# A change to a kernel

A Trainium2 kernel in Tile. Each change is traced through the code before it is run; then its result is given, and at the end why.

## The inputs

From the reference program:

~~~python
kernel_name = 'mk_flamingo_gated_d1_seqx_r4_5f5b74'
~~~

The reference program's inputs, by name, type and shape:

~~~text
x: float32 [4, 512, 512]
ctx_2048: float32 [4, 1024, 512]
g_xattn: float32 [1]
g_ffn: float32 [1]
L0_xattn_Wq: float32 [512, 512]
L0_xattn_bq: float32 [512]
L0_xattn_Wkv: float32 [512, 1024]
L0_xattn_bkv: float32 [1024]
L0_xattn_Wp: float32 [512, 512]
L0_xattn_bp: float32 [512]
L0_ffn_w1: float32 [2048, 512]
L0_ffn_b1: float32 [2048]
L0_ffn_ln_g: float32 [2048]
L0_ffn_ln_b: float32 [2048]
L0_ffn_w2: float32 [512, 2048]
L0_ffn_b2: float32 [512]
~~~

## The kernel

This version passes the check below. Parts that the changes do not touch are left out, as marked.

~~~python
import math
from collections import defaultdict
from contextlib import ExitStack
from functools import partial
import concourse.bass as bass
import concourse.tile as tile
from concourse import mybir
from concourse._compat import with_exitstack
from concourse.masks import make_identity
F32 = mybir.dt.float32
BF16 = mybir.dt.bfloat16
F16 = mybir.dt.float16
I16 = mybir.dt.int16
U8 = mybir.dt.uint8
I32 = mybir.dt.int32
AF = mybir.ActivationFunctionType
ALU = mybir.AluOpType
AX = mybir.AxisListType
PSUM = bass.MemoryType.PSUM
DRAM = bass.MemoryType.DRAM
P = 128
EPS = 1e-5
MAGIC = 12582912.0
LN255 = math.log(255.0)
INT_STEP = 2.0**-24
@with_exitstack
def flamingo_kernel(
    ctx: ExitStack,
    tc: tile.TileContext,
    x: bass.AP,
    cond: bass.AP,
    g_xattn: bass.AP,
    g_ffn: bass.AP,
    wq: bass.AP,
    bq: bass.AP,
    wkv: bass.AP,
    bkv: bass.AP,
    wp: bass.AP,
    bp: bass.AP,
    w1: bass.AP,
    b1: bass.AP,
    ln_g: bass.AP,
    ln_b: bass.AP,
    w2: bass.AP,
    b2: bass.AP,
    out: bass.AP,
):
    nc = tc.nc
    x = x.flatten_outer_dims()
    cond = cond.flatten_outer_dims()
    out = out.flatten_outer_dims()
    NQ, C = x.shape
    NK = cond.shape[0]
    H, HD = 16, 32
    INNER = w1.shape[0]
    QT, KT, CC, IC = NQ // P, NK // P, C // P, INNER // P
    HPG = P // HD
    NG = H // HPG
    QSCALE = 1.0 / math.sqrt(HD)
    def row(v, width):
        return v.rearrange("(a w) -> a w", a=1).broadcast_to([P, width])
    keep = ctx.enter_context(tc.tile_pool(name="keep", bufs=1))
    dram = ctx.enter_context(tc.tile_pool(name="dram", bufs=1, space=DRAM))
    ident = keep.tile([P, P], F32, name="ident")
    make_identity(nc, ident)
    ident_b = keep.tile([P, P], BF16, name="ident_b")
    nc.vector.tensor_copy(ident_b, ident)
    ones = keep.tile([P, P], F32, name="ones")
    nc.vector.memset(ones, 1.0)
    eps = keep.tile([P, 1], F32, name="eps")
    nc.vector.memset(eps, EPS)
    c128 = keep.tile([P, 1], F32, name="c128")
    nc.vector.memset(c128, 128.0)
    ln255 = keep.tile([P, 1], F32, name="ln255")
    nc.vector.memset(ln255, LN255)
    tg1 = keep.tile([P, 1], F32, name="tg1")
    nc.sync.dma_start(tg1, row(g_xattn, 1))
    tg2 = keep.tile([P, 1], F32, name="tg2")
    nc.sync.dma_start(tg2, row(g_ffn, 1))
    nc.scalar.activation(tg1, tg1, AF.Tanh)
    nc.scalar.activation(tg2, tg2, AF.Tanh)
    sq = keep.tile([P, QT, H], F32, name="sq")
    nsq = keep.tile([P, QT, H], F32, name="nsq")
    sv = keep.tile([P, NG], F32, name="sv")
    isv = keep.tile([P, NG], F32, name="isv")
    bv = keep.tile([P, NG], F32, name="bv")
    rowsum = keep.tile([P, QT, H], F32, name="rowsum")
    KB = 512
    q4d = dram.tile([NQ, HPG * C], BF16, name="q4d")
    k4d = dram.tile([NK // HPG, HPG * C], BF16, name="k4d")
    skd = dram.tile([H, NK], F32, name="skd")
    VB = 4
    cTd = [dram.tile([P, CC, VB * P], F32, name=f"cTd{n}") for n in range(KT // VB)]
    vtd = [dram.tile([P, NK], F32, name=f"vtd{g}") for g in range(NG)]
    TG = 4
    ods = [dram.tile([C, TG * P], F32, name=f"od{n}") for n in range(QT // TG)]
    w1q = dram.tile([INNER, C], BF16, name="w1q")
    w2q = dram.tile([C, INNER], F16, name="w2q")
    ws = keep.tile([P, 2], F32, name="ws")
    iws = keep.tile([P, 2], F32, name="iws")
    def rstd_of(pool, var, scale=1.0):
        r = pool.tile([P, 1], F32, tag="rstd", name="rstd")
        nc.scalar.activation(r, var, AF.Sqrt, bias=eps, scale=scale)
        nc.vector.reciprocal(r, r)
        return r
    def stats_of(pool, t, n):
        st = pool.tile([P, n // 512, nc.vector.BN_STATS_DIM], F32, tag=f"st{n}", name="st")
        for i in range(n // 512):
            nc.vector.bn_stats(st[:, i, :], t[:, i * 512 : (i + 1) * 512])
        mv = pool.tile([P, nc.vector.BN_AGGR_DIM], F32, tag="mv", name="mv")
        nc.vector.bn_aggr(mv, st)
        return mv
    def round_to(dst, src):
        nc.vector.tensor_scalar(dst, src, MAGIC, MAGIC, ALU.add, ALU.subtract)
    NR = 9
    wp_sb = keep.tile([P, CC, C], F32, name="wp_sb")
    vecs = {}
    for name in ("bp", "b2"):
        vecs[name] = keep.tile([P, C], F32, name=f"{name}_sb")
    b1r = keep.tile([NR, INNER], BF16, name="b1r")
    def load_for_ffn(pool):
        nc.gpsimd.dma_start(wp_sb, wp.rearrange("(c p) n -> p c n", p=P))
        for name, v, tg in (("bp", bp, tg1), ("b2", b2, tg2)):
            nc.gpsimd.dma_start(vecs[name], row(v, C))
            nc.gpsimd.tensor_scalar(vecs[name], vecs[name], tg, 0.0, ALU.mult, ALU.add)
        bf = pool.tile([1, INNER], F32, tag="wt", name="bf")
        nc.gpsimd.dma_start(bf, b1.rearrange("(a w) -> a w", a=1))
        for n in range(3):
            part = pool.tile([1, INNER], BF16, tag="wi", name="part")
            nc.gpsimd.tensor_copy(part, bf)
            if n < 2:
                nc.gpsimd.tensor_tensor(bf, bf, part, ALU.subtract)
            for a in range(3):
                nc.gpsimd.dma_start(b1r[3 * a + n : 3 * a + n + 1, :], part)
    def key_tile(n):
        a, b = divmod(n, HPG)
        return (a // HPG * HPG + b) * HPG + a % HPG
    at_tile = {key_tile(n): n for n in range(KT)}
    right = partial(tc.tile_pool, side="right")
    flex = ctx.enter_context(right(name="flex", bufs=1))
    vqp = ctx.enter_context(right(name="vq", bufs=2))
    ah = ctx.enter_context(right(name="ah", bufs=2))
    fs = ctx.enter_context(tc.tile_pool(name="fs", bufs=2))
    def view(t, at, shape, dtype):
        n = math.prod(shape) * mybir.dt.size(dtype)
        v = t[:, at : at + n].bitcast(dtype)
        return v.rearrange("p (a b) -> p a b", a=shape[0]) if len(shape) == 2 else v
    KIB = 1024
    fx = flex.tile([P, 21 * KIB], U8, name="fx")
    class Ring:
        def __init__(self, *views):
            self.views, self.n = views, 0
        def next(self):
            self.n += 1
            return self.views[(self.n - 1) % len(self.views)]
    def ring(t, at, shape, dtype, n):
        size = math.prod(shape) * mybir.dt.size(dtype)
        return Ring(*(view(t, at + k * size, shape, dtype) for k in range(n)))
    vqs = {}
    heads = {}
    PIECES = 8
    def load_piece(h, n):
        if h not in heads:
            heads[h] = (
                ah.tile([P, 1, NK // HPG], BF16, name="kT"),
                ah.tile([P, NK], F32, name="skb"),
                ah.tile([P, 1, NQ], BF16, name="qT"),
            )
        kT, skb, qT = heads[h]
        if n in (2, 3):
            a = (n - 2) * NK // 2
            nc.sync.dma_start(
                skb[:, a : a + NK // 2],
                skd[h : h + 1, a : a + NK // 2].broadcast_to([P, NK // 2]),
            )
            return
        dst, src, n = (kT, k4d, n) if n < 2 else (qT, q4d, n - 4)
        a = n * KB
        nc.sync.dma_start_transpose(
            dst[:, :, a : a + KB], src[a : a + KB, h * P : (h + 1) * P]
        )
    def value_scale(g, vmx):
        nc.vector.tensor_reduce(
            sv[:, g : g + 1], vmx, AX.X, ALU.max, apply_absolute_value=True
        )
        nc.vector.tensor_scalar(
            sv[:, g : g + 1], sv[:, g : g + 1], 1.0 / 127.0, 1e-8, ALU.mult, ALU.max
        )
        nc.vector.reciprocal(isv[:, g : g + 1], sv[:, g : g + 1])
    def value_integers(vi, g, vt):
        nc.scalar.activation(vi, vt, AF.Identity, scale=isv[:, g : g + 1])
        return vi
    def values_by_key(vh, g, j, vi):
        nc.gpsimd.tensor_copy(vh, vi)
        if g not in vqs:
            vqs[g] = vqp.tile([P, KT, P], F16, name="vq")
        nc.sync.dma_start_transpose(vqs[g][:, j * VB : (j + 1) * VB, :], vh)
    def projection_step(g):
        nc.gpsimd.tensor_scalar(
            wp_sb[:, g, :], wp_sb[:, g, :], sv[:, g : g + 1], 1.0 / INT_STEP, ALU.mult, ALU.mult
        )
    def integers(pool, f, scale):
        f3 = f.rearrange("p (h d) -> p h d", d=HD)
        amax = pool.tile([P, H], F32, tag="amax", name="amax")
        nc.vector.tensor_reduce(amax, f3, AX.X, ALU.max, apply_absolute_value=True)
        nc.vector.tensor_scalar(scale, amax, 1.0 / 127.0, 1e-8, ALU.mult, ALU.max)
        inv = pool.tile([P, H], F32, tag="inv", name="inv")
        nc.vector.reciprocal(inv, scale)
        nc.vector.tensor_tensor(f3, f3, inv.unsqueeze(2).to_broadcast([P, H, HD]), ALU.mult)
    def transposed(t, psum, tT):
        pt = psum.tile([P, CC, P], F32, tag="tr", name="tr")
        for c in range(CC):
            nc.tensor.transpose(pt[:, c, :], t[:, c * P : (c + 1) * P], ident)
        nc.scalar.copy(tT, pt)
        return tT
    def values_weight(g):
        return wkv[:, C + g * P : C + (g + 1) * P].rearrange("(c p) n -> p c n", p=P)
    def heads3(ap):
        return ap.rearrange("p (h d) -> p h d", d=HD)
    with tc.tile_pool(name="pw", bufs=1) as pw, tc.tile_pool(
        name="pp", bufs=2
    ) as pp, tc.tile_pool(name="pl", bufs=3) as pl, tc.tile_pool(
        name="wr", bufs=2
    ) as wr, tc.tile_pool(name="ps", bufs=2, space=PSUM) as ps:
        WP = C // P
        wabs = pw.tile([P, 2, 2 * WP], F32, name="wabs")
        def weight_piece(n, i, mats):
            v = mats[n].rearrange("(a p) c -> p a c", p=P)
            k = v.shape[1] // WP
            return v[:, i * k : (i + 1) * k, :], k
        def piece_sum(j):
            n, i = divmod(j, WP)
            src, k = weight_piece(n, i, (w1, w2))
            wt = wr.tile([P, INNER], F32, name="wt")
            nc.scalar.dma_start(wt.rearrange("p (a c) -> p a c", a=k), src)
            for half in range(2):
                w_h = wt[:, half * INNER // 2 : (half + 1) * INNER // 2]
                at = 2 * i + half
                nc.scalar.activation(w_h, w_h, AF.Abs, accum_out=wabs[:, n, at : at + 1])
        def weight_scales():
            part = pw.tile([P, 2], F32, name="part")
            nc.vector.tensor_reduce(part, wabs, AX.X, ALU.add)
            tot = ps.tile([P, 2], F32, tag="mm", name="tot")
            nc.tensor.matmul(tot, ones, part, start=True, stop=True)
            nc.vector.tensor_scalar(ws, tot, 1.0 / (C * INNER), 1e-5, ALU.mult, ALU.max)
            nc.vector.reciprocal(iws, ws)
        def piece_ternary(j):
            n, i = divmod(j, WP)
            src, k = weight_piece(n, i, (w1, w2))
            dst, _ = weight_piece(n, i, (w1q, w2q))
            wt = wr.tile([P, INNER], F32, name="wt")
            nc.scalar.dma_start(wt.rearrange("p (a c) -> p a c", a=k), src)
            nc.gpsimd.tensor_scalar(wt, wt, iws[:, n : n + 1], MAGIC, ALU.mult, ALU.add)
            nc.gpsimd.tensor_scalar(wt, wt, -MAGIC, 1.0, ALU.add, ALU.mult)
            wi = wr.tile([P, INNER], (BF16, F16)[n], tag="wi", name="wi")
            nc.gpsimd.tensor_scalar(wi, wt, 1.0, -1.0, ALU.min, ALU.max)
            nc.scalar.dma_start(dst, wi.rearrange("p (a c) -> p a c", a=k))
        wk_sb = [pw.tile([P, C], F32, name=f"wk{c}_sb") for c in range(CC)]
        wv_sb = pw.tile([P, CC, P], F32, name="wv_sb")
        for c in range(CC):
            nc.scalar.dma_start(wk_sb[c], wkv[c * P : (c + 1) * P, :C])
        nc.scalar.dma_start(wv_sb, values_weight(0))
        bk_sb = pw.tile([P, C], F32, name="bk_sb")
        nc.gpsimd.dma_start(bk_sb, row(bkv[:C], C))
        nc.gpsimd.dma_start(bv, bkv[C:].rearrange("(g p) -> p g", p=P))
        wq_sb = pw.tile([P, CC, C], F32, name="wq_sb")
        nc.gpsimd.dma_start(wq_sb, wq.rearrange("(c p) n -> p c n", p=P))
        bq_sb = pw.tile([P, C], F32, name="bq_sb")
        nc.gpsimd.dma_start(bq_sb, row(bq, C))
        nc.vector.tensor_scalar(bq_sb, bq_sb, QSCALE, None, ALU.mult)
        def rows_by_group():
            return pp.tile([P, H, HPG, HD], BF16, name="rows4")
        skall = pw.tile([P, H, KT], F32, name="skall")
        vt = view(fx, 0, (KT // VB, VB * P), F32)
        vmx = pw.tile([P, KT // VB], F32, name="vmx")
        for t in range(KT):
            ct = pl.tile([P, C], F32, tag="in", name="ct")
            kt = key_tile(t)
            nc.sync.dma_start(ct, cond[kt * P : (kt + 1) * P, :])
            if t % VB == 0:
                cT = pp.tile([P, CC, VB * P], F32, name="cT")
            at = slice(t % VB * P, (t % VB + 1) * P)
            transposed(ct, ps, cT[:, :, at])
            kacc = ps.tile([P, C], F32, tag="mm", name="kacc")
            for c in range(CC):
                nc.tensor.matmul(
                    kacc, cT[:, c, at], wk_sb[c], start=(c == 0), stop=(c == CC - 1)
                )
            kf = pp.tile([P, C], F32, tag="f", name="kf")
            nc.vector.tensor_tensor(kf, kacc, bk_sb, ALU.add)
            integers(pp, kf, skall[:, :, kt])
            if t % HPG == 0:
                r4 = rows_by_group()
            round_to(r4[:, :, t % HPG, :], heads3(kf))
            if t % HPG == HPG - 1:
                j = t // HPG
                nc.sync.dma_start(
                    k4d[j * P : (j + 1) * P, :], r4.rearrange("p h r d -> p (h r d)")
                )
            if t % VB == VB - 1:
                j = t // VB
                nc.sync.dma_start(cTd[j], cT)
                vacc = ps.tile([P, VB * P], F32, tag="v", name="vacc")
                for c in range(CC):
                    nc.tensor.matmul(
                        vacc, wv_sb[:, c, :], cT[:, c, :], start=(c == 0), stop=(c == CC - 1)
                    )
                nc.scalar.activation(vt[:, j, :], vacc, AF.Identity, bias=bv[:, 0:1])
                nc.vector.tensor_reduce(
                    vmx[:, j : j + 1], vt[:, j, :], AX.X, ALU.max, apply_absolute_value=True
                )
            if 2 <= t < 18 and t % 2 == 0:
                piece_sum((t - 2) // 2)
            if t == 12:
                load_for_ffn(wr)
            if t == 20:
                weight_scales()
            if t >= 22 and t % 3 == 1:
                piece_ternary((t - 22) // 3)
        pt = ps.tile([P, CC, P], F32, tag="tr", name="skp")
        for c in range(CC):
            a = c * HPG
            nc.tensor.transpose(
                pt[:, c, :], skall[:, a : a + HPG, :].rearrange("p h t -> p (h t)"), ident
            )
        skT = pp.tile([P, CC, P], F32, tag="tT", name="skT")
        nc.scalar.copy(skT, pt)
        nc.sync.dma_start(skd.rearrange("(c a) (t n) -> (a t) c n", c=CC, n=P), skT)
        value_scale(0, vmx)
        for t in range(QT):
            xt = pl.tile([P, C], F32, tag="in", name="xt")
            nc.sync.dma_start(xt, x[t * P : (t + 1) * P, :])
            mv = stats_of(pp, xt, C)
            r = rstd_of(pp, mv[:, 1:2])
            xn = pp.tile([P, C], F32, name="xn")
            nc.vector.tensor_scalar(xn, xt, mv[:, 0:1], r, ALU.subtract, ALU.mult)
            xT = transposed(xn, ps, pp.tile([P, CC, P], F32, tag="tT", name="xT"))
            acc = ps.tile([P, C], F32, tag="mm", name="qacc")
            for c in range(CC):
                nc.tensor.matmul(
                    acc, xT[:, c, :], wq_sb[:, c, :], start=(c == 0), stop=(c == CC - 1)
                )
            qf = pp.tile([P, C], F32, tag="f", name="qf")
            nc.vector.scalar_tensor_tensor(qf, acc, QSCALE, bq_sb, ALU.mult, ALU.add)
            integers(pp, qf, sq[:, t, :])
            r4 = rows_by_group()
            round_to(r4[:, :, 0, :], heads3(qf))
            nc.scalar.copy(
                r4[:, :, 1:, :], r4[:, :, 0:1, :].to_broadcast([P, H, HPG - 1, HD])
            )
            nc.sync.dma_start(
                q4d[t * P : (t + 1) * P, :], r4.rearrange("p h r d -> p (h r d)")
            )
            nc.gpsimd.tensor_scalar(nsq[:, t, :], sq[:, t, :], -1.0, 0.0, ALU.mult, ALU.add)
            if t % 2 == 0:
                vi = value_integers(
                    pp.tile([P, VB * P], I16, name="vi"), 0, vt[:, t // 2, :]
                )
                values_by_key(pp.tile([P, VB * P], F16, name="vh"), 0, t // 2, vi)
            if t in (0, 4, 8, 12):
                piece_ternary(4 + t // 4)
            if 1 <= t <= 4:
                load_piece(0, t - 1)
            if t in (6, 10, 14):
                load_piece(0, 4 + (t - 6) // 4)
        load_piece(0, 7)
        projection_step(0)
    CHUNKS = ((0, 1536), (1536, 1536), (3072, 1024))
    late = partial(tc.tile_pool, reuse_waits="tile")
    asb = ctx.enter_context(late(name="as", bufs=2))
    ar = ctx.enter_context(late(name="ar", bufs=3))
    at = ctx.enter_context(late(name="at", bufs=2))
    asc = ctx.enter_context(late(name="asc", bufs=2, space=PSUM))
    aav = ctx.enter_context(late(name="aav", bufs=1, space=PSUM))
    wvs = ring(fx, 0, (CC, P), F32, 2)
    cTs = ring(fx, 4 * KIB, (CC, 256), F32, 2)
    vgs = ring(fx, 12 * KIB, (VB * P,), F32, 2)
    vis = ring(fx, 16 * KIB, (VB * P,), I16, 2)
    vhs = ring(fx, 18 * KIB, (VB * P,), F16, 2)
    PAIR = (H - 2) * QT
    steps = [(h, t) for h in range(H - 2) for t in range(QT)] + [
        (h, tg * TG + a) for tg in range(QT // TG) for h in (H - 2, H - 1) for a in range(TG)
    ]
    live = {}
    plan = defaultdict(list)
    VW = 256
    NV = NK // VW
    def plan_group(g, i):
        wv_g = wvs.next()
        vmx = fs.tile([P, KT // VB], F32, name="vmx")
        state = {}
        def load(j):
            cT = cTs.next()
            b, a = divmod(j * VW, VB * P)
            nc.sync.dma_start(cT, cTd[b][:, :, a : a + VW])
            state["cT", j] = cT
        def product(j, c):
            if c == 0:
                state["acc"] = aav.tile([P, 512], F32, name="vacc")[:, :VW]
            nc.tensor.matmul(
                state["acc"], wv_g[:, c, :], state["cT", j][:, c, :],
                start=(c == 0), stop=(c == CC - 1),
            )
        def leave(j):
            b, a = divmod(j * VW, VB * P)
            if a == 0:
                state["v", b] = vgs.next()
            nc.scalar.activation(
                state["v", b][:, a : a + VW],
                state.pop("acc"),
                AF.Identity,
                bias=bv[:, g : g + 1],
            )
            state.pop(("cT", j))
        def store(b):
            v = state.pop(("v", b))
            nc.vector.tensor_reduce(
                vmx[:, b : b + 1], v, AX.X, ALU.max, apply_absolute_value=True
            )
            nc.sync.dma_start(vtd[g][:, b * VB * P : (b + 1) * VB * P], v)
        def fetch(j):
            vt = vgs.next()
            nc.sync.dma_start(vt, vtd[g][:, j * VB * P : (j + 1) * VB * P])
            state["vt", j] = vt
        def integer(j):
            state["vi", j] = value_integers(vis.next(), g, state.pop(("vt", j)))
        def turn(j):
            values_by_key(vhs.next(), g, j, state.pop(("vi", j)))
        nc.sync.dma_start(wv_g, values_weight(g))
        load(0)
        for j in range(NV):
            u = i + 1 + 3 * j
            for c in range(CC):
                plan[u + c // 2, c % 2 * 2].append(partial(product, j, c))
            if j + 1 < NV:
                plan[u, 1].append(partial(load, j + 1))
            plan[u + 1, 2].append(partial(leave, j))
            if (j + 1) * VW % (VB * P) == 0:
                plan[u + 2, 1].append(partial(store, j * VW // (VB * P)))
        u = i + 1 + 3 * NV
        plan[u + 2, 0].append(partial(value_scale, g, vmx))
        plan[u + 2, 2].append(partial(projection_step, g))
        for j in range(KT // VB):
            plan[u + 1 + j, 1].append(partial(fetch, j))
            plan[u + 3 + j, 0].append(partial(integer, j))
            plan[u + 4 + j, 0].append(partial(turn, j))
    def scores(i, n):
        h, t = steps[i]
        kT, skb, qT = heads[h]
        if n == 0:
            live[i] = (
                asb.tile([P, NK], F32, name="s"),
                ar.tile([P, len(CHUNKS)], F32, name="m3"),
            )
        s, m3 = live[i]
        k0, w = CHUNKS[n]
        ps_s = asc.tile([P, CHUNKS[0][1]], F32, name="ps_s")
        for b in range(k0 // KB, (k0 + w) // KB):
            a, r = divmod(b, HPG)
            rows = slice(r * HD, (r + 1) * HD)
            nc.tensor.matmul(
                ps_s[:, b * KB - k0 : (b + 1) * KB - k0],
                qT[rows, 0, t * P : (t + 1) * P],
                kT[rows, 0, a * KB : (a + 1) * KB],
                start=True,
                stop=True,
                tile_position=(r * HD, 0),
            )
        nc.vector.tensor_tensor_reduce(
            s[:, k0 : k0 + w],
            ps_s[:, :w],
            skb[:, k0 : k0 + w],
            1.0,
            m3[:, n - 1 : n] if n else -3.0e38,
            ALU.mult,
            ALU.max,
            m3[:, n : n + 1],
        )
    def exps(i):
        h, t = steps[i]
        s, m3 = live.pop(i)
        nb = ar.tile([P, 1], F32, name="nb")
        nc.scalar.activation(
            nb,
            m3[:, len(CHUNKS) - 1 :],
            AF.Identity,
            bias=ln255,
            scale=nsq[:, t, h : h + 1],
        )
        r = ar.tile([P, NK], U8, name="r")
        nc.scalar.activation(
            r.rearrange("p (n two) -> p two n", two=2),
            s.rearrange("p (two n) -> p two n", two=2),
            AF.Exp,
            bias=nb,
            scale=sq[:, t, h : h + 1],
            accum_out=rowsum[:, t, h : h + 1],
        )
        if t % 2 == 0:
            heads["p", h, t // 2] = at.tile([P, 2, KT // 2, P], I16, name="pT", bufs=5)
        nc.sync.dma_start_transpose(
            heads["p", h, t // 2][:, t % 2, :, :],
            r.bitcast(I16),
        )
        if t % TG == TG - 1:
            plan_values(i, h, t // TG)
    def plan_values(i, h, tg):
        pTs = [heads.pop(("p", h, tg * TG // 2 + u)) for u in range(TG // 2)]
        acc = aav.tile([P, 512], F32, name="acc")[:, :P]
        vq = vqs[h // HPG]
        NW = KT // 2 // 4
        spreads = {}
        def spread(k, u, cast=nc.gpsimd.tensor_copy):
            if u == 0:
                spreads[k] = at.tile([P, TG, 2 * NW, P], F16, name="rT")
# ... lines 516 to 538 left out
        def leave():
            o = ar.tile([P, P], F32, name="o", bufs=2)
            nc.scalar.copy(o, acc)
            nc.scalar.dma_start(
                ods[tg][h * HD : (h + 1) * HD, :].rearrange("d (c q) -> c d q", c=TG), o
            )
# ... lines 545 to 549 left out
    GT = 2
    NGT = QT // GT
    dq1 = keep.tile([P, QT], F32, name="dq1")
    w1T = view(fx, 0, (CC, INNER), BF16)
    xis = ring(fx, 16 * KIB, (GT, C + P), BF16, 2).views
    less = keep.tile([1, P], F16, name="less")
    ones_h = keep.tile([P, 1], F16, name="ones_h")
    X, W2 = {}, []
    fm = {}
    def put_x(g, t, at):
        for k in range(GT):
            X[g * GT + k] = view(t, at + 4 * C * k, (C,), F32)
    def bytes_of(t):
        v = t if len(t.shape) == 2 else t.rearrange("p a b -> p (a b)")
        return v.bitcast(U8)
    def take_head():
        return [
            bytes_of(ah.tile([P, *shape], dtype, name=name))
            for name, shape, dtype in (
                ("kT", (1, NK // HPG), BF16), ("skb", (NK,), F32), ("qT", (1, NQ), BF16)
            )
        ]
    def take_values():
        v = bytes_of(vqp.tile([P, KT, P], F16, name="vq"))
        put_x(0, v, 0)
        fm["o"] = ring(v, 4 * KIB, (NG, P), F32, 2)
        fm["step_w"] = ring(fx, 16 * KIB + 2 * GT * (C + P), (H, HD), F32, 1)
    def take_first_head():
        a, b, c = take_head()
        fm["junk"] = a
        put_x(1, b, 0)
        fm["xn"] = view(b, 4 * KIB, (GT, C), F32)
        fm["xqT"] = ring(b, 8 * KIB, (CC + 1, GT * P), BF16, 2)
        fm["wsum"] = view(b, 13 * KIB, (C,), F16)[:1, :]
        fm["wide"] = view(b, 14 * KIB, (H, HD), F32)
        fm["o"] = Ring(*ring(c, 0, (NG, P), F32, 2).views, *fm["o"].views)
    def take_second_head():
        a, b, c = take_head()
        fm["step_w"] = Ring(fm["wide"], view(a, 0, (H, HD), F32))
        vecs["lg"] = view(b, 0, (INNER,), F32)
        vecs["lb"] = view(b, 8 * KIB, (INNER,), F32)
        put_x(2, c, 0)
        ps_a, ps_b = (asc.tile([P, 1536], F32, name="ps_s") for _ in range(2))
        fm["ph"] = Ring(*(p[:, :1024].rearrange("p (n w) -> p n w", n=2) for p in (ps_a, ps_b)))
        fm["tr"], fm["py"] = ps_a[:, 1024:], ps_b[:, 1024:]
    def take_scores():
        ss = [bytes_of(asb.tile([P, NK], F32, name="s")) for _ in range(2)]
        fm["hs"] = [view(s, 8 * KIB * k, (INNER,), F32) for s in ss for k in range(2)]
        fm["h"] = Ring(*fm["hs"])
    def take_rest():
        pTs = [bytes_of_4(at.tile([P, 2, KT // 2, P], I16, name="pT", bufs=5)) for _ in range(5)]
        rTs = [bytes_of_4(at.tile([P, TG, KT // 4, P], F16, name="rT")) for _ in range(2)]
        rs = [ar.tile([P, NK], U8, name="r") for _ in range(3)]
        vq = bytes_of(vqp.tile([P, KT, P], F16, name="vq"))
# ... lines 604 to 615 left out
        fm["py2"] = Ring(*(aav.tile([P, 512], F32, name=name) for name in ("acc", "vacc")))
    def bytes_of_4(t):
        return t.rearrange("p a b c -> p (a b c)").bitcast(U8)
    def small(name, w=GT, bufs=2):
        return fs.tile([P, w], F32, name=name, bufs=bufs)
    def newton(v):
        n = v.shape[1]
        y = small(f"y{n}", n)
        nc.vector.tensor_scalar(
            y.bitcast(I32), v.bitcast(I32), -0.5, float(0x5F3759DF), ALU.mult, ALU.add
        )
        u = small(f"yu{n}", n)
        for _ in range(3):
            nc.vector.scalar_tensor_tensor(u, y, -0.5, y, ALU.mult, ALU.mult)
            nc.vector.tensor_tensor(u, u, v, ALU.mult)
            nc.vector.scalar_tensor_tensor(y, u, 1.5, y, ALU.add, ALU.mult)
        return [y[:, k * GT : (k + 1) * GT] for k in range(n // GT)]
# ... lines 633 to 655 left out
    def factors_q(gq):
        v = small("vq_")
        nc.vector.tensor_scalar(
            v, ff.pop(("ss", gq)), 1.0 / INNER, EPS, ALU.mult, ALU.add
        )
        (r,) = newton(v)
        dq2 = small("dq2", bufs=3)
        ff["sc", gq] = quant_scales("h", ff.pop(("ah", gq)), r, 1, dq2)
        nc.vector.tensor_scalar(dq2, dq2, tg2, 1.0 / INT_STEP, ALU.mult, ALU.mult)
        ff["dq2", gq] = dq2
    def has(g):
        return 0 <= g < NGT
    def quant_scales(tag, a, r2, w, dq):
        nc.vector.tensor_tensor(a, a, r2, ALU.mult)
        nc.vector.tensor_scalar(a, a, 1e-5, None, ALU.max)
        sc = small(f"sc{tag}")
        nc.vector.reciprocal(sc, a)
        nc.vector.scalar_tensor_tensor(sc, sc, 127.0, r2, ALU.mult, ALU.mult)
        nc.vector.tensor_scalar(dq, a, 1.0 / 127.0, ws[:, w : w + 1], ALU.mult, ALU.mult)
        return sc
    ff = {}
    def tiles(g):
        return range(g * GT, (g + 1) * GT)
    def load_x(t):
        nc.sync.dma_start(X[t], x[t * P : (t + 1) * P, :])
    def load_o(t):
        o = fm["o"].next()
        tg, a = divmod(t, TG)
        nc.sync.dma_start(
            o, ods[tg][:, a * P : (a + 1) * P].rearrange("(g p) n -> p g n", p=P)
        )
        ff["o", t] = o
    def bias_x(t):
        nc.gpsimd.tensor_tensor(X[t], X[t], vecs["bp"], ALU.add)
    def steps_x(g):
        step = fs.tile([P, GT, H], F32, name="step")
        nc.vector.reciprocal(step, rowsum[:, g * GT : (g + 1) * GT, :])
        for i, t in enumerate(tiles(g)):
            ff["step", t] = step[:, i, :]
    def wide_step(t):
        step_w = fm["step_w"].next()
        step = ff.pop(("step", t))
        nc.scalar.copy(step_w, step.unsqueeze(2).to_broadcast([P, H, HD]))
        ff["step_w", t] = step_w
    def bias_y(g):
        for t in tiles(g):
            nc.gpsimd.tensor_tensor(X[t], X[t], vecs["b2"], ALU.add)
    def turned_steps(t, pst=None):
        if ("step_w", t) not in ff:
            wide_step(t)
# ... lines 706 to 714 left out
    def scale_o(t):
        o = ff["o", t]
        nc.vector.tensor_tensor(o, ff.pop(("pst", t)), o, ALU.mult)
    def project(t):
        o = ff.pop(("o", t))
        ff["py", t] = fm["py"]
        for k in range(NG):
            nc.tensor.matmul(
                fm["py"], o[:, k, :], wp_sb[:, k, :], start=(k == 0), stop=(k == NG - 1)
            )
    def residual_x(t):
        py = ff.pop(("py", t))
        nc.vector.scalar_tensor_tensor(X[t], py, tg1, X[t], ALU.mult, ALU.add)
        st = fs.tile([P, nc.vector.BN_STATS_DIM], F32, name="st")
        nc.vector.bn_stats(st, X[t])
        if t % GT == 0:
            ff["mv", t // GT] = fs.tile([P, GT, nc.vector.BN_AGGR_DIM], F32, name="mv")
        nc.vector.bn_aggr(ff["mv", t // GT][:, t % GT, :], st)
    def integers_x(g):
        mv = ff.pop(("mv", g))
        r, r2 = ff.pop(("rx", g))
        xn = fm["xn"]
# ... lines 737 to 742 left out
        nc.vector.tensor_reduce(a, xn, AX.X, ALU.max, apply_absolute_value=True)
# ... lines 744 to 759 left out
    def turned_x(t):
        g, i = divmod(t, GT)
        pt = fm["tr"].bitcast(BF16)
        pt = pt[:, : (CC + 1) * P].rearrange("p (c n) -> p c n", c=CC + 1)
        for c in range(CC + 1):
            nc.tensor.transpose(pt[:, c, :], xis[g % 2][:, i, c * P : (c + 1) * P], ident_b)
        ff["ptx", t] = pt
    def turned_x_out(t):
        g, i = divmod(t, GT)
        if i == 0:
            ff["xqT", g] = fm["xqT"].next()
        nc.scalar.copy(ff["xqT", g][:, :, i * P : (i + 1) * P], ff.pop(("ptx", t)))
# ... lines 772 to 794 left out
    def gelu(g):
        sg = small("sg")
        for i, t in enumerate(tiles(g)):
            nc.scalar.activation(
                ff["h", t], ff["h", t], AF.Gelu, accum_out=sg[:, i : i + 1]
            )
        nm = small("nm")
        nc.scalar.activation(nm, sg, AF.Copy, scale=-1.0 / INNER)
        ff["nm", g] = nm
    def squares(t, acc, bias=0.0):
        nc.scalar.activation(fm["junk"], ff["h", t], AF.Square, bias=bias, accum_out=acc)
    def variance(g):
        sv_ = small("sv_")
        for i, t in enumerate(tiles(g)):
            squares(t, sv_[:, i : i + 1], ff["nm", g][:, i : i + 1])
        ff["var", g] = sv_
# ... lines 811 to 822 left out
    def norm_squares(t):
        g, i = divmod(t, GT)
        squares(t, ff["ss", g][:, i : i + 1])
    def integers_h(t):
        g, i = divmod(t, GT)
        hi = fm["hi"].next()
        nc.scalar.activation(
            hi, ff.pop(("h", t)), AF.Identity, bias=c128, scale=ff["sc", g][:, i : i + 1]
        )
        hT = fm["hT"].next()
        nc.sync.dma_start_transpose(hT, hi.bitcast(F16))
        ff["hT", t] = hT
    def result(t):
        g, i = divmod(t, GT)
        hT = ff.pop(("hT", t))
        py = fm["py2"].next()
        for k in range(IC):
            nc.tensor.matmul(
                py, hT[:, k, :], W2[k // 8][:, k % 8, :], start=(k == 0), stop=False
            )
        nc.tensor.matmul(py, less, fm["wsum"], start=False, stop=True)
        ff["py2", t] = py
    def residual_y(t):
        g, i = divmod(t, GT)
        py = ff.pop(("py2", t))
        nc.vector.scalar_tensor_tensor(
            X[t], py, ff["dq2", g][:, i : i + 1], X[t], ALU.mult, ALU.add
        )
        nc.sync.dma_start(out[t * P : (t + 1) * P, :], X[t])
    def weight_sums():
        pw2 = fm["py2"].next()[:1, :]
        for k in range(IC):
            nc.tensor.matmul(
                pw2, ones_h, W2[k // 8][:, k % 8, :], start=(k == 0), stop=(k == IC - 1)
            )
        nc.vector.tensor_copy(fm["wsum"], pw2)
    def turn(s):
        gx, gi, gn, gy = s + 2, s + 1, s - 1, s - 2
        def run(f, g, *i):
            if has(g):
                f(*(g * GT + k for k in i) if i else (g,))
# ... lines 864 to 868 left out
        for n2 in range(2):
            run(lambda t: hidden(t, n2), s, 0)
            if n2 == 0:
                run(norm_squares, gn, 0)
# ... lines 873 to 875 left out
        for n2 in range(2):
            run(lambda t: hidden(t, n2), s, 1)
            if n2 == 0:
                run(normal, gn, 1)
# ... lines 880 to 909 left out
    def at_unit(i, n, *fs_):
        plan[i, n].extend(fs_)
    def first_steps(t):
        turned_steps(t, aav.tile([P, 512], F32, name="vacc"))
    def first_project(t, n):
        half, k = divmod(n, NG)
        if n == 0:
            ff["py", t] = aav.tile([P, 512], F32, name="vacc")
        cols = slice(half * C // 2, (half + 1) * C // 2)
        nc.tensor.matmul(
            ff["py", t][:, cols], ff["o", t][:, k, :], wp_sb[:, k, cols],
            start=(k == 0), stop=(k == NG - 1),
        )
    for j in range(8):
        a = j * INNER // 8
        at_unit(
            190 + 3 * j, 1,
            partial(
                nc.sync.dma_start_transpose,
                w1T[:, :, a : a + INNER // 8],
                w1q[a : a + INNER // 8, :],
            ),
        )
    at_unit(201, 0, take_values)
    at_unit(201, 1, partial(nc.gpsimd.memset, xis[0][:, :, C:], 0.0))
    for t in range(2):
        at_unit(240, t, partial(load_x, t))
# ... lines 937 to 955 left out
    with tc.manual_schedule():
        nc.vector.memset(less, -128.0 * INT_STEP)
        nc.vector.memset(ones_h, 1.0)
        for i in range(len(steps)):
            h, t = steps[i]
            for n in range(len(CHUNKS)):
                scores(i, n)
                if n == 0 and t == 0 and h % HPG == 0 and h // HPG + 1 < NG:
                    plan_group(h // HPG + 1, i)
                if n == 0 and i:
                    exps(i - 1)
                for run in plan.pop((i, n), ()):
                    run()
            if h + 2 < H and t % 2 == 0:
                load_piece(h + 1, t // 2)
            if 0 <= i - PAIR < TG:
                for n in ((0, 4), (2, 1), (3, 5), (6, 7))[i - PAIR]:
                    load_piece(H - 1, n)
        last = len(steps)
        def rest(i, n):
            return plan.pop((i, n), [])
        def run(fs_):
            for f in fs_:
                f()
        exps(last - 1)
        casts = []
        for i in range(last, last + 8):
            for f in rest(i, 2):
                if isinstance(f, partial) and i < last + 4:
                    casts.append(partial(f, cast=nc.scalar.copy))
                else:
                    casts.append(f)
        casts = iter(casts)
        def cast(n):
            for _ in range(n):
                next(casts, lambda: None)()
        take_second_head()
        take_scores()
        nc.gpsimd.memset(xis[1][:, :, C:], 0.0)
        for t in tiles(2):
            load_x(t)
# ... lines 997 to 1013 left out
        for name, v in (("lg", ln_g), ("lb", ln_b)):
            nc.sync.dma_start(vecs[name], row(v, INNER))
        steps_x(2)
        hidden(0, 0)
# ... lines 1018 to 1065 left out
_INS = [
# ... lines 1067 to 1070 left out
_OUTS = [((4, 512, 512), "float32")]
def kernel(**inputs):
# ... lines 1073 to 1079 left out
    for name in _INS:
        a = _np.ascontiguousarray(inputs[name])
        arrays[f"in_{name}_dram"] = a
        args.append(nc.dram_tensor(f"in_{name}_dram", a.shape, _mybir.dt.from_np(a.dtype), kind="ExternalInput").ap())
    for i, (shape, dtype) in enumerate(_OUTS):
        dt = _mybir.dt.from_np(_np.dtype(dtype))
        args.append(nc.dram_tensor(f"out_{i}_dram", shape, dt, kind="ExternalOutput").ap())
# ... lines 1087 to 1092 left out
~~~

## The check

Each version is built for the chip and then run in the instruction-level simulator with its race detector on. The run must end, and the outputs must be finite and agree with the reference within bounds. A version can fail by a data race, a semaphore race, a deadlock, NaN or inf, wrong values, a read of memory that it has not written, or a refusal by the build. The simulator fills memory that was never written with NaN and refuses most reads of bytes that still belong to an earlier tile. Tile gives a tile its slot at its first write; tiles of one tag take their slots in the order in which the code first writes them, while other ready work may be reordered; a deadlock over slots is found when the kernel is built.

## Change 1, to the kernel above

~~~diff
--- before.py
+++ after.py
@@ -119,12 +119,15 @@
         vecs[name] = keep.tile([P, C], F32, name=f"{name}_sb")
     b1r = keep.tile([NR, INNER], BF16, name="b1r")
     def load_for_ffn(pool):
-        nc.gpsimd.dma_start(wp_sb, wp.rearrange("(c p) n -> p c n", p=P))
+        nc.sync.dma_start(wp_sb, wp.rearrange("(c p) n -> p c n", p=P))
         for name, v, tg in (("bp", bp, tg1), ("b2", b2, tg2)):
-            nc.gpsimd.dma_start(vecs[name], row(v, C))
+            nc.sync.dma_start(vecs[name], row(v, C))
+        bf = pool.tile([1, INNER], F32, tag="wt", name="bf")
+        nc.sync.dma_start(bf, b1.rearrange("(a w) -> a w", a=1))
+        return bf
+    def vectors_for_ffn(bf, pool):
+        for name, tg in (("bp", tg1), ("b2", tg2)):
             nc.gpsimd.tensor_scalar(vecs[name], vecs[name], tg, 0.0, ALU.mult, ALU.add)
-        bf = pool.tile([1, INNER], F32, tag="wt", name="bf")
-        nc.gpsimd.dma_start(bf, b1.rearrange("(a w) -> a w", a=1))
         for n in range(3):
             part = pool.tile([1, INNER], BF16, tag="wi", name="part")
             nc.gpsimd.tensor_copy(part, bf)
@@ -224,15 +227,20 @@
     ) as wr, tc.tile_pool(name="ps", bufs=2, space=PSUM) as ps:
         WP = C // P
         wabs = pw.tile([P, 2, 2 * WP], F32, name="wabs")
+        pieces = []
         def weight_piece(n, i, mats):
             v = mats[n].rearrange("(a p) c -> p a c", p=P)
             k = v.shape[1] // WP
             return v[:, i * k : (i + 1) * k, :], k
-        def piece_sum(j):
+        def piece_load(j):
             n, i = divmod(j, WP)
             src, k = weight_piece(n, i, (w1, w2))
             wt = wr.tile([P, INNER], F32, name="wt")
-            nc.scalar.dma_start(wt.rearrange("p (a c) -> p a c", a=k), src)
+            nc.sync.dma_start(wt.rearrange("p (a c) -> p a c", a=k), src)
+            pieces.append(wt)
+        def piece_sum(j):
+            n, i = divmod(j, WP)
+            wt = pieces.pop(0)
             for half in range(2):
                 w_h = wt[:, half * INNER // 2 : (half + 1) * INNER // 2]
                 at = 2 * i + half
@@ -246,125 +254,183 @@
             nc.vector.reciprocal(iws, ws)
         def piece_ternary(j):
             n, i = divmod(j, WP)
-            src, k = weight_piece(n, i, (w1, w2))
-            dst, _ = weight_piece(n, i, (w1q, w2q))
-            wt = wr.tile([P, INNER], F32, name="wt")
-            nc.scalar.dma_start(wt.rearrange("p (a c) -> p a c", a=k), src)
-            nc.gpsimd.tensor_scalar(wt, wt, iws[:, n : n + 1], MAGIC, ALU.mult, ALU.add)
-            nc.gpsimd.tensor_scalar(wt, wt, -MAGIC, 1.0, ALU.add, ALU.mult)
+            wt = pieces.pop(0)
+            nc.scalar.activation(wt.bitcast(I32), wt, AF.Identity, scale=iws[:, n : n + 1])
             wi = wr.tile([P, INNER], (BF16, F16)[n], tag="wi", name="wi")
-            nc.gpsimd.tensor_scalar(wi, wt, 1.0, -1.0, ALU.min, ALU.max)
-            nc.scalar.dma_start(dst, wi.rearrange("p (a c) -> p a c", a=k))
+            nc.gpsimd.tensor_scalar(wi, wt.bitcast(I32), 1.0, -1.0, ALU.min, ALU.max)
+            pieces.append(wi)
+        def piece_store(j):
+            n, i = divmod(j, WP)
+            dst, k = weight_piece(n, i, (w1q, w2q))
+            nc.sync.dma_start(dst, pieces.pop(0).rearrange("p (a c) -> p a c", a=k))
         wk_sb = [pw.tile([P, C], F32, name=f"wk{c}_sb") for c in range(CC)]
         wv_sb = pw.tile([P, CC, P], F32, name="wv_sb")
-        for c in range(CC):
-            nc.scalar.dma_start(wk_sb[c], wkv[c * P : (c + 1) * P, :C])
-        nc.scalar.dma_start(wv_sb, values_weight(0))
+        wq_sb = pw.tile([P, CC, C], F32, name="wq_sb")
         bk_sb = pw.tile([P, C], F32, name="bk_sb")
-        nc.gpsimd.dma_start(bk_sb, row(bkv[:C], C))
-        nc.gpsimd.dma_start(bv, bkv[C:].rearrange("(g p) -> p g", p=P))
-        wq_sb = pw.tile([P, CC, C], F32, name="wq_sb")
-        nc.gpsimd.dma_start(wq_sb, wq.rearrange("(c p) n -> p c n", p=P))
         bq_sb = pw.tile([P, C], F32, name="bq_sb")
-        nc.gpsimd.dma_start(bq_sb, row(bq, C))
-        nc.vector.tensor_scalar(bq_sb, bq_sb, QSCALE, None, ALU.mult)
-        def rows_by_group():
-            return pp.tile([P, H, HPG, HD], BF16, name="rows4")
         skall = pw.tile([P, H, KT], F32, name="skall")
         vt = view(fx, 0, (KT // VB, VB * P), F32)
         vmx = pw.tile([P, KT // VB], F32, name="vmx")
-        for t in range(KT):
-            ct = pl.tile([P, C], F32, tag="in", name="ct")
-            kt = key_tile(t)
-            nc.sync.dma_start(ct, cond[kt * P : (kt + 1) * P, :])
-            if t % VB == 0:
-                cT = pp.tile([P, CC, VB * P], F32, name="cT")
-            at = slice(t % VB * P, (t % VB + 1) * P)
-            transposed(ct, ps, cT[:, :, at])
-            kacc = ps.tile([P, C], F32, tag="mm", name="kacc")
+        LEAD, END = 8, 4
+        order = [("k", t) for t in range(LEAD)]
+        for t in range(QT - END):
+            a = LEAD + 2 * t
+            order += [("q", t), ("k", a), ("k", a + 1)]
+        order += [("q", t) for t in range(QT - END, QT)]
+        assert len(order) == KT + QT
+        rows_in, turned = {}, {}
+        rows4 = {}
+        def load_rows(i):
+            kind, t = order[i]
+            rows_in[i] = pl.tile([P, C], F32, tag="in", name="in")
+            src, n = (cond, key_tile(t)) if kind == "k" else (x, t)
+            nc.sync.dma_start(rows_in[i], src[n * P : (n + 1) * P, :])
+        def normalise(i):
+            xt = rows_in[i]
+            mv = stats_of(pp, xt, C)
+            r = rstd_of(pp, mv[:, 1:2])
+            nc.vector.tensor_scalar(xt, xt, mv[:, 0:1], r, ALU.subtract, ALU.mult)
+        def turn_rows(i):
+            kind, t = order[i]
+            if kind == "q":
+                tT = pp.tile([P, CC, P], F32, tag="tT", name="xT")
+            else:
+                if t % VB == 0:
+                    rows4["cT"] = pp.tile([P, CC, VB * P], F32, name="cT")
+                tT = rows4["cT"][:, :, t % VB * P : (t % VB + 1) * P]
+            turned[i] = transposed(rows_in.pop(i), ps, tT)
+        def project_rows(i):
+            kind, t = order[i]
+            tT = turned.pop(i)
+            acc = ps.tile([P, C], F32, tag="mm", name=f"{kind}acc")
             for c in range(CC):
                 nc.tensor.matmul(
-                    kacc, cT[:, c, at], wk_sb[c], start=(c == 0), stop=(c == CC - 1)
+                    acc,
+                    tT[:, c, :],
+                    wk_sb[c] if kind == "k" else wq_sb[:, c, :],
+                    start=(c == 0),
+                    stop=(c == CC - 1),
                 )
-            kf = pp.tile([P, C], F32, tag="f", name="kf")
-            nc.vector.tensor_tensor(kf, kacc, bk_sb, ALU.add)
-            integers(pp, kf, skall[:, :, kt])
-            if t % HPG == 0:
-                r4 = rows_by_group()
-            round_to(r4[:, :, t % HPG, :], heads3(kf))
-            if t % HPG == HPG - 1:
-                j = t // HPG
-                nc.sync.dma_start(
-                    k4d[j * P : (j + 1) * P, :], r4.rearrange("p h r d -> p (h r d)")
-                )
-            if t % VB == VB - 1:
-                j = t // VB
-                nc.sync.dma_start(cTd[j], cT)
+            if kind == "k" and t % VB == VB - 1:
                 vacc = ps.tile([P, VB * P], F32, tag="v", name="vacc")
                 for c in range(CC):
                     nc.tensor.matmul(
-                        vacc, wv_sb[:, c, :], cT[:, c, :], start=(c == 0), stop=(c == CC - 1)
+                        vacc, wv_sb[:, c, :], rows4["cT"][:, c, :],
+                        start=(c == 0), stop=(c == CC - 1),
                     )
-                nc.scalar.activation(vt[:, j, :], vacc, AF.Identity, bias=bv[:, 0:1])
-                nc.vector.tensor_reduce(
-                    vmx[:, j : j + 1], vt[:, j, :], AX.X, ALU.max, apply_absolute_value=True
+                nc.scalar.activation(vt[:, t // VB, :], vacc, AF.Identity, bias=bv[:, 0:1])
+            return acc
+        def quantise_rows(i, acc):
+            kind, t = order[i]
+            f = pp.tile([P, C], F32, tag="f", name="f")
+            if kind == "k":
+                nc.vector.tensor_tensor(f, acc, bk_sb, ALU.add)
+                integers(pp, f, skall[:, :, key_tile(t)])
+                if t % HPG == 0:
+                    rows4["k"] = pp.tile([P, H, HPG, HD], BF16, name="rows4k")
+                round_to(rows4["k"][:, :, t % HPG, :], heads3(f))
+                if t % VB == VB - 1:
+                    nc.vector.tensor_reduce(
+                        vmx[:, t // VB : t // VB + 1], vt[:, t // VB, :], AX.X, ALU.max,
+                        apply_absolute_value=True,
+                    )
+            else:
+                nc.vector.scalar_tensor_tensor(f, acc, QSCALE, bq_sb, ALU.mult, ALU.add)
+                integers(pp, f, sq[:, t, :])
+                r4 = rows4["q", t] = pp.tile([P, H, HPG, HD], BF16, name="rows4q")
+                round_to(r4[:, :, 0, :], heads3(f))
+                nc.gpsimd.tensor_scalar(nsq[:, t, :], sq[:, t, :], -1.0, 0.0, ALU.mult, ALU.add)
+        def spread_rows(i):
+            kind, t = order[i]
+            if kind == "q":
+                r4 = rows4["q", t]
+                nc.scalar.copy(
+                    r4[:, :, 1:, :], r4[:, :, 0:1, :].to_broadcast([P, H, HPG - 1, HD])
                 )
-            if 2 <= t < 18 and t % 2 == 0:
-                piece_sum((t - 2) // 2)
-            if t == 12:
-                load_for_ffn(wr)
-            if t == 20:
-                weight_scales()
-            if t >= 22 and t % 3 == 1:
-                piece_ternary((t - 22) // 3)
-        pt = ps.tile([P, CC, P], F32, tag="tr", name="skp")
-        for c in range(CC):
-            a = c * HPG
-            nc.tensor.transpose(
-                pt[:, c, :], skall[:, a : a + HPG, :].rearrange("p h t -> p (h t)"), ident
-            )
-        skT = pp.tile([P, CC, P], F32, tag="tT", name="skT")
-        nc.scalar.copy(skT, pt)
-        nc.sync.dma_start(skd.rearrange("(c a) (t n) -> (a t) c n", c=CC, n=P), skT)
-        value_scale(0, vmx)
-        for t in range(QT):
-            xt = pl.tile([P, C], F32, tag="in", name="xt")
-            nc.sync.dma_start(xt, x[t * P : (t + 1) * P, :])
-            mv = stats_of(pp, xt, C)
-            r = rstd_of(pp, mv[:, 1:2])
-            xn = pp.tile([P, C], F32, name="xn")
-            nc.vector.tensor_scalar(xn, xt, mv[:, 0:1], r, ALU.subtract, ALU.mult)
-            xT = transposed(xn, ps, pp.tile([P, CC, P], F32, tag="tT", name="xT"))
-            acc = ps.tile([P, C], F32, tag="mm", name="qacc")
+        def store_rows(i):
+            kind, t = order[i]
+            if kind == "q":
+                nc.sync.dma_start(
+                    q4d[t * P : (t + 1) * P, :],
+                    rows4.pop(("q", t)).rearrange("p h r d -> p (h r d)"),
+                )
+            elif t % HPG == HPG - 1:
+                j = t // HPG
+                nc.sync.dma_start(
+                    k4d[j * P : (j + 1) * P, :],
+                    rows4["k"].rearrange("p h r d -> p (h r d)"),
+                )
+        def store_turned(i):
+            kind, t = order[i]
+            if kind == "k" and t % VB == VB - 1:
+                nc.sync.dma_start(cTd[t // VB], rows4["cT"])
+        def key_scales():
+            pt = ps.tile([P, CC, P], F32, tag="tr", name="skp")
             for c in range(CC):
-                nc.tensor.matmul(
-                    acc, xT[:, c, :], wq_sb[:, c, :], start=(c == 0), stop=(c == CC - 1)
+                a = c * HPG
+                nc.tensor.transpose(
+                    pt[:, c, :], skall[:, a : a + HPG, :].rearrange("p h t -> p (h t)"), ident
                 )
-            qf = pp.tile([P, C], F32, tag="f", name="qf")
-            nc.vector.scalar_tensor_tensor(qf, acc, QSCALE, bq_sb, ALU.mult, ALU.add)
-            integers(pp, qf, sq[:, t, :])
-            r4 = rows_by_group()
-            round_to(r4[:, :, 0, :], heads3(qf))
-            nc.scalar.copy(
-                r4[:, :, 1:, :], r4[:, :, 0:1, :].to_broadcast([P, H, HPG - 1, HD])
-            )
-            nc.sync.dma_start(
-                q4d[t * P : (t + 1) * P, :], r4.rearrange("p h r d -> p (h r d)")
-            )
-            nc.gpsimd.tensor_scalar(nsq[:, t, :], sq[:, t, :], -1.0, 0.0, ALU.mult, ALU.add)
-            if t % 2 == 0:
-                vi = value_integers(
-                    pp.tile([P, VB * P], I16, name="vi"), 0, vt[:, t // 2, :]
-                )
-                values_by_key(pp.tile([P, VB * P], F16, name="vh"), 0, t // 2, vi)
-            if t in (0, 4, 8, 12):
-                piece_ternary(4 + t // 4)
-            if 1 <= t <= 4:
-                load_piece(0, t - 1)
-            if t in (6, 10, 14):
-                load_piece(0, 4 + (t - 6) // 4)
-        load_piece(0, 7)
-        projection_step(0)
+            skT = pp.tile([P, CC, P], F32, tag="tT", name="skT")
+            nc.scalar.copy(skT, pt)
+            nc.sync.dma_start(skd.rearrange("(c a) (t n) -> (a t) c n", c=CC, n=P), skT)
+            value_scale(0, vmx)
+        extra = defaultdict(list)
+        extra[0] += [partial(nc.sync.dma_start, wv_sb, values_weight(0))]
+        extra[1] += [
+            partial(nc.sync.dma_start, bv, bkv[C:].rearrange("(g p) -> p g", p=P)),
+        ]
+        extra[3] += [
+            partial(nc.sync.dma_start, wq_sb, wq.rearrange("(c p) n -> p c n", p=P)),
+            partial(nc.sync.dma_start, bq_sb, row(bq, C)),
+        ]
+        extra[4] += [partial(nc.vector.tensor_scalar, bq_sb, bq_sb, QSCALE, None, ALU.mult)]
+        for j in range(8):
+            extra[6 + 2 * j].append(partial(piece_load, j))
+            extra[8 + 2 * j].append(partial(piece_sum, j))
+            extra[24 + 2 * j + j // 2].append(partial(piece_load, j))
+            extra[26 + 2 * j + j // 2].append(partial(piece_ternary, j))
+            extra[28 + 2 * j + j // 2].insert(0, partial(piece_store, j))
+        extra[23] += [weight_scales]
+        def ffn_load():
+            pieces.append(load_for_ffn(wr))
+        extra[22].append(ffn_load)
+        extra[23].append(lambda: vectors_for_ffn(pieces.pop(0), wr))
+        LASTK = KT + QT - END - 1
+        for n in range(4):
+            extra[LASTK + 1 + n].append(partial(load_piece, 0, n))
+        with tc.manual_schedule():
+            load_rows(0)
+            for c in range(CC):
+                nc.scalar.dma_start(wk_sb[c], wkv[c * P : (c + 1) * P, :C])
+            nc.sync.dma_start(bk_sb, row(bkv[:C], C))
+            for i in range(1, 4):
+                load_rows(i)
+            turn_rows(0)
+            n = len(order)
+            for i in range(n + 2):
+                if i + 4 < n:
+                    load_rows(i + 4)
+                if i + 1 < n:
+                    turn_rows(i + 1)
+                if 0 <= i - 1 < n:
+                    spread_rows(i - 1)
+                if i + 2 < n and order[i + 2][0] == "q":
+                    normalise(i + 2)
+                if i < n:
+                    acc = project_rows(i)
+                    store_turned(i)
+                    quantise_rows(i, acc)
+                if i == LASTK + 1:
+                    key_scales()
+                if 0 <= i - 2 < n:
+                    store_rows(i - 2)
+                for f in extra.pop(i, ()):
+                    f()
+            assert not extra
+            for m in range(4):
+                load_piece(0, 4 + m)
+            projection_step(0)
     CHUNKS = ((0, 1536), (1536, 1536), (3072, 1024))
     late = partial(tc.tile_pool, reuse_waits="tile")
     asb = ctx.enter_context(late(name="as", bufs=2))
@@ -383,6 +449,14 @@
     ]
     live = {}
     plan = defaultdict(list)
+    first = {}
+    def first_integer(j):
+        first[j] = value_integers(vis.next(), 0, vt[:, j, :])
+    def first_turn(j):
+        values_by_key(vhs.next(), 0, j, first.pop(j))
+    for j in range(KT // VB):
+        plan[j // 2, 1 + j % 2].append(partial(first_integer, j))
+        plan[1 + j // 2, j % 2].append(partial(first_turn, j))
     VW = 256
     NV = NK // VW
     def plan_group(g, i):
@@ -960,7 +1034,7 @@
             h, t = steps[i]
             for n in range(len(CHUNKS)):
                 scores(i, n)
-                if n == 0 and t == 0 and h % HPG == 0 and h // HPG + 1 < NG:
+                if n == 0 and t == (5 if h == 0 else 0) and h % HPG == 0 and h // HPG + 1 < NG:
                     plan_group(h // HPG + 1, i)
                 if n == 0 and i:
                     exps(i - 1)
~~~

### Trace

1. Hunks in order.
- `load_for_ffn`: moves `wp_sb`, `vecs` and `bf` loads from gpsimd to sync and returns `bf`. New `vectors_for_ffn(bf, pool)` holds the gpsimd arithmetic and the `part` tiles (tag "wi").
- Pieces: `piece_load`, `piece_sum`, `piece_ternary` and `piece_store` share the list `pieces`, with tags "wt" and "wi" in `wr` (bufs=2). Rounding moves to a ScalarE int32 write.
- Projections: key and query loops become one `order` list with staged functions. Tags are "in" (`pl`, bufs=3), "cT", "tT", "f", "rows4k" and "rows4q" (`pp`, bufs=2), and PSUM "tr", "mm", "v" (bufs=2). State lives in `rows_in`, `turned` and `rows4`, all under `tc.manual_schedule()`.
- Group 0 values: `first_integer` and `first_turn` move into the attention plan, reading `vt` in `fx`.
- `plan_group` for head 0 moves from t == 0 to t == 5.

2. Sizes. The output is 4 × 512 rows, so NQ = 2048 and QT = 16. `CHUNKS` ends at 4096, so NK = 4096 and KT = 32. CC = 4, HPG = 128 // 32 = 4, VB = 4. `order` has k0..k7 at 0..7, then q0, k8, k9 at 8..10, q1, k10, k11 at 11..13, and so on to q11, k30, k31 at 41..43, then q12..q15 at 44..47. The length is 48, which the assert accepts. `LASTK` = 48 - 4 - 1 = 43, the place of k31.

3. Does the `pieces` list hand each caller its own tile? `extra[6]` is load(0). `extra[8]` is sum(0), then load(1). This continues to `extra[20]` = sum(6), load(7), and `extra[22]` = sum(7), `ffn_load`. At 23 `weight_scales` runs, then `vectors_for_ffn` pops `bf`. At 24 load(0) runs; at 26 ternary(0) pops wt0 and appends wi0, then load(1) appends wt1. At 28 `insert(0, ...)` puts store(0) first, so wi0 is popped, then wt1 by ternary(1). At 29 load(2), at 30 store(1) pops wi1. The last are load(7) at 41, ternary(7) at 43 and store(7) at 45, inside the 50 trips. The FIFO matches throughout.

4. Are the piece operands legal? `wt.bitcast(I32)` is a 4-byte view of SBUF, written elementwise in place by ScalarE. GpSimd then reads int32 in SBUF and writes BF16 or F16 to SBUF. No PSUM operand reaches GpSimd. `iws` comes from trip 23, before trip 26.

5. Do the row loads outrun the "in" tag? The prologue issues `load_rows(0)` to `load_rows(3)` on three slots. The fourth load waits until `turn_rows(0)` has read slot 0. That transpose needs load 0, `ident` and a PSUM slot, none of them behind load 3. In trip 0 load 4 waits on `turn_rows(1)`, whose inputs come from load 1. Across separate engine queues there is no cycle. Only an allocator that insists on complete program order would object, which the printed lines do not settle. This remains a secondary risk.

6. Which `cT` does the value product read? In trip i the calls are `turn_rows(i + 1)`, later `acc = project_rows(i)`, then `store_turned(i)`. The allocation is `if t % VB == 0: rows4["cT"] = pp.tile(...)` inside `turn_rows`.
Prologue: `turn_rows(0)` makes tile A and fills columns 0..127. Trip 0 turns k1 into A at 128..255; trip 1 turns k2; trip 2 turns k3, so A is full.
Trip 3: `turn_rows(4)` has t = 4 and 4 % 4 = 0, so `rows4["cT"]` becomes tile B. `transposed` fills only B columns 0..127.
Then `project_rows(3)`: its key matmuls use `turned.pop(3)`, a view of A, which is right. Since t % VB == 3, it next issues `wv_sb[:, c, :], rows4["cT"][:, c, :]`, all 512 columns of B.

7. Has anybody written columns 128..511 of B? B takes the second slot of "cT" in `pp`, and k5, k6 and k7 are turned into it only in trips 4, 5 and 6, after this matmul in code order. Dependencies cannot order a read behind writers that come later in the code. The slot has held no earlier `cT`, and no line writes it at all. So the matmul takes bytes without a writer. `store_turned(3)` then copies the same B into `cTd[0]`, again over 512 columns.

8. Is that crossing repeated? k7 is at 7 and order[8] is q0, whose turn uses "tT", so B is still current at trip 7. k11 at 13 is followed by q2, and k31 at 43 by q12. The `cT` crossing therefore occurs once, at trip 3, on every schedule.

9. The same question for `rows4["k"]`, stored two trips late by `store_rows(i - 2)`. Trip 0 creates tile R0; trips 1..3 fill its slices 1..3. Trip 4 quantises k4, and `if t % HPG == 0` replaces it by R1, slice 0 written. Trip 5 writes slice 1 of R1, then calls `store_rows(3)`: t = 3, 3 % 4 == 3, so the DMA reads `rows4["k"].rearrange("p h r d -> p (h r d)")`, which is R1. Slices 2 and 3 of R1 are written in trips 6 and 7. This is a second whole-tile read with half the bytes unwritten, and R0 is never stored.
For k7 at 7 the store is in trip 9, after k8 has replaced the tile, so it recurs. For k11 at 13 the store is in trip 15, and k12 (a % 4 == 0) sits at 15, so it is replaced there too. For k31 at 43 no key follows, and that store is right.

10. Query rows: `rows4["q", t]` is keyed by t. The spread is one trip later and the store two trips later, and `pop` takes the right tile. q12, q13 and q14 in succession ask for two "rows4q" slots; the third waits for the store of the first, issued in the trip where q14 is quantised but after the request. On separate queues the SP store of q12 depends only on ScalarE's spread in the next trip, so there is no dependence back on q14.

11. Scales: `key_scales` at trip 44 follows `quantise_rows(43)`, so `skall` and `vmx` have all their writers. `load_piece(0, 2)` runs at `extra[46]`, after `skd` is written.

12. Attention side: `vt` spans fx 0..16 KiB, `vis` 16..18 KiB, `vhs` 18..20 KiB, within 21 KiB. `first_integer(7)` is at plan (3, 2) and the last turn at (4, 1). `plan_group(1, 5)` first overwrites fx at i = 5, behind those reads. `vqs[0]` exists from plan (1, 0), before `exps(3)` calls `plan_values` at i = 4. The products' exact places are partly left out and are not guessed at.

13. Weighing. Step 6 is certain on every schedule: in trip 3 TensorE reads 384 columns of a `cT` tile that no instruction has written. Step 9 follows in trip 5 by the same kind of fault. Since the simulator fills such bytes with NaN, a NaN report is the nearest alternative label, and a slot deadlock in the build (steps 5 and 10) is the next. The forecast is a read of never-written memory.

Verdict before the run: it reads memory that it has not written, or goes out of bounds (chance of passing: 2 in 100).

### Result

The version read memory that it had not written, or went out of bounds.

~~~text
RuntimeError: Attempt to read data for sbuf tensor cT_246 (id: 57) accessed memory that's partially uninitialized
~~~

## Trying a fix

Step 6 found it: the message's cT_246 is tile B, current under `rows4["cT"]` when trip 3 runs the value product; step 9 names the same slip for `rows4["k"]`. Each reader needs its own group's tile, so keys by group keep the staging and mend both.

~~~diff
--- before.py
+++ after.py
@@ -297,6 +297,6 @@
             else:
                 if t % VB == 0:
-                    rows4["cT"] = pp.tile([P, CC, VB * P], F32, name="cT")
-                tT = rows4["cT"][:, :, t % VB * P : (t % VB + 1) * P]
+                    rows4["cT", t // VB] = pp.tile([P, CC, VB * P], F32, name="cT")
+                tT = rows4["cT", t // VB][:, :, t % VB * P : (t % VB + 1) * P]
             turned[i] = transposed(rows_in.pop(i), ps, tT)
         def project_rows(i):
@@ -316,5 +316,5 @@
                 for c in range(CC):
                     nc.tensor.matmul(
-                        vacc, wv_sb[:, c, :], rows4["cT"][:, c, :],
+                        vacc, wv_sb[:, c, :], rows4["cT", t // VB][:, c, :],
                         start=(c == 0), stop=(c == CC - 1),
                     )
@@ -328,6 +328,6 @@
                 integers(pp, f, skall[:, :, key_tile(t)])
                 if t % HPG == 0:
-                    rows4["k"] = pp.tile([P, H, HPG, HD], BF16, name="rows4k")
-                round_to(rows4["k"][:, :, t % HPG, :], heads3(f))
+                    rows4["k", t // HPG] = pp.tile([P, H, HPG, HD], BF16, name="rows4k")
+                round_to(rows4["k", t // HPG][:, :, t % HPG, :], heads3(f))
                 if t % VB == VB - 1:
                     nc.vector.tensor_reduce(
@@ -359,10 +359,10 @@
                 nc.sync.dma_start(
                     k4d[j * P : (j + 1) * P, :],
-                    rows4["k"].rearrange("p h r d -> p (h r d)"),
+                    rows4.pop(("k", j)).rearrange("p h r d -> p (h r d)"),
                 )
         def store_turned(i):
             kind, t = order[i]
             if kind == "k" and t % VB == VB - 1:
-                nc.sync.dma_start(cTd[t // VB], rows4["cT"])
+                nc.sync.dma_start(cTd[t // VB], rows4.pop(("cT", t // VB)))
         def key_scales():
             pt = ps.tile([P, CC, P], F32, tag="tr", name="skp")
~~~

The product and `store_turned(3)` now read tile A, and `store_rows(3)` reads R0, all fully written. Lifetimes grow, but two slots suffice: the third `cT` is wanted in trip 8, after the store in trip 3, and the third `rows4k` in trip 9, after the store in trip 5. No space is added. The remaining risk is a fault in the later parts that the first run never reached, chiefly the group 0 products against `first_turn`, whose lines are partly left out. Chance of passing: 84 in 100.

The patched version passed the check.

The pass confirms that tiles keyed by group let the run end with values in bounds; the patched version was not run on a chip. It cures the fault: each product and store reads the tile of its own group, and no wait or copy is added. It gives up no staging, only keeps each tile's slot until its real last use. The `rows4["k"]` edits were not tested alone, so that second fault rests on the code.

## Why change 1 failed

The deciding rule is that the bytes which a matmul or a DMA store reads from a tile must have been written to that tile before the read, and a writer later in the code does not count. It comes from the stated check and the message.

In the original kernel `cT` and `r4` were locals. Each full tile had its product and store in the iteration that filled it, before the next allocation.

By the code a chip would be harmed too: the first group-0 value block would be computed from the wrong tile, and `cTd[0]` would receive it.

The trace in hindsight. Steps 6 and 7 decided it. Step 7 has one false phrase: "no line writes it at all". Key 4 writes columns 0..127 in trip 3, and keys 5 to 7 write the rest in trips 4 to 6. The recounts of steps 3, 8 and 9 hold. The failing run already answers the slot doubts of steps 5 and 10 for the build: its message is a read error from the run, and a deadlock over slots is found when the kernel is built. The pass adds that the patched version, whose tiles live longer, also builds and runs to the end. It answers as well the forecast's doubt about the group 0 products against `first_turn`, for that version, though their exact places stay in left-out lines.

To carry over. When a loop is split into stages that run trips apart, check each dictionary entry or handle a late stage reads against the trip in which an early stage replaces it, above all where a block of several tiles ends and the next begins.
